# A change to a kernel

A Trainium2 kernel in raw Bass. Each change is traced through the code before it is run; then its result is given, and at the end why.

## The inputs

From the reference program:

~~~python
kernel_name = 'mk_sandwich_d1_jaxref_r4_e4b3e1'
~~~

The reference program's inputs, by name, type and shape:

~~~text
L0_attn_x: float32 [8, 512, 256]
L0_attn_W_qkv: float32 [768, 256]
L0_attn_W_o: float32 [256, 256]
L0_attn_W_LTM: float32 [16, 16, 16]
L0_attn_V_gs: float32 [16]
L0_attn_V_T0: float32 [16]
L0_attn_beta_tau: float32 [16]
L0_attn_beta_gm: float32 [16]
L0_attn_C_ch: float32 [16]
L0_attn_gamma: float32 [16]
L0_attn_alpha_ppd: float32 [1]
L0_attn_IC_threshold: float32 [1]
L0_ffn_W_fc: float32 [1024, 256]
L0_ffn_W_proj: float32 [256, 1024]
~~~

## The kernel

This version passes the check below. Parts that the changes do not touch are left out, as marked.

~~~python
from contextlib import ExitStack
import numpy as np
import concourse.bass as bass
from concourse import mybir
F32 = mybir.dt.float32
F32R = mybir.dt.float32r
BF16 = mybir.dt.bfloat16
ALU = mybir.AluOpType
ACT = mybir.ActivationFunctionType
AX = mybir.AxisListType
B, L, D, H, DK, F = 8, 512, 256, 16, 16, 1024
P = 128
# ... lines 13 to 19 left out
HS = SLOTS // HALVES
# ... lines 21 to 25 left out
STEPS, BETA, THRESHOLD = 5, 0.9, 1.0
def spike_count(y):
    mem, spikes = np.float32(0), 0
    for _ in range(STEPS):
# ... lines 30 to 33 left out
def spike_drives():
    out = []
    for k in range(1, STEPS + 1):
# ... lines 37 to 44 left out
def step_features(s):
    j = s % HS
    first = j // 2 + 8 * (j % 2)
    return s // HS, (first, first + 4)
def build(nc, x, w_qkv, w_o, w_fc, w_proj, w_ltm, head_params, shared_params, ident, head_mask, pick, out):
    ctx = ExitStack()
    with ctx:
# ... lines 52 to 89 left out
        tail_nmr = sb("tail_nmr", [P, TILES])
        passed = sb("passed", [P, TILES, D])
        total = {n: sb(f"total{n}", [P, TILES]) for n in (1, 4)}
        minus_mean = {4: sb("minus_mean4", [P, TILES])}
        minus_mean_x = [sb(f"minus_mean_x{i}", [P, TILES]) for i in range(3)]
        minus_half = sb("minus_half", [P, TILES])
        xa = sb("xa", [P, TILES, D])
        xf = sb("xf", [P, KT, L])
        xt = sb("xt", [P, 2, KT, L], F32R)
        kc = sb("kc", [P, L])
        ksq = sb("ksq", [P, L])
        kdev = sb("kdev", [P, TILES * HH])
        krd = sb("krd", [P, TILES * HH])
        krx = sb("krx", [P, TILES, DK, HH])
        kf = sb("kf", [P, L])
        qf = sb("qf", [P, HALVES, L])
        vf = sb("vf", [P, HALVES, L])
        vrep = sb("vrep", [P, NV, L])
        v_rows = nc.dram_tensor("v_rows", (2 * HALVES, P, L), F32, kind="Internal").ap()
        state = sb("state", [P, NS, 2, L])
        prod = sb("prod", [P, NZ, 2, L])
        yt = sb("yt", [P, HALVES, L])
        oo = sb("oo", [P, TILES, D])
        x1 = [sb(f"x1_{i}", [P, TILES, D]) for i in range(2)]
        x1f = sb("x1f", [P, KT, L])
        x1t = sb("x1t", [P, 2, KT, L], F32R)
        hr = sb("hr", [P, 2, L])
        ht = sb("ht", [P, FT, L])
        yf = sb("yf", [P, TILES, D])
        spk = sb("spk", [P, TILES, D])
        sign = sb("sign", [P, 2, STEPS, 2, D], BF16)
        drive_sb = sb("drive_sb", [P, STEPS])
        ident_b = sb("ident_b", [P, P], BF16)
        wfc_raw = ht[:, :, :].rearrange("p f l -> p (f l)")[:, 0:KT * F].rearrange("p (t n) -> p t n", t=KT)
        wqkv_raw = state[:, :, :, :].rearrange("p z i l -> p (z i l)")[:, 0:KT * 3 * D].rearrange(
            "p (t n) -> p t n", t=KT)
        p_u = [ps(f"p_u{i}", [P, L]) for i in range(NU)]
        p_k = ps("p_k", [P, L])
        p_y = ps("p_y", [P, L])
        p_a = ps("p_a", [P, L])
        p_c = [ps(f"p_c{i}", [P, L]) for i in range(2)]
        S = {name: sem(name) for name in """
            x_in wv_in wkq_in params_in tables_in weights_in again_in out_done
            setup_ready setup_exp wv_high wv_low wk_high wk_low wq_high wq_low wide_high wide_low
            halves_set ones_ready wv_mean wv_centred wkq_mean wkq_centred wide_mean wide_copied wide_centred wo_mean wo_centred tables_done setup_step
            n1_stats n1_sum n1_mean n1_var n1_dev n1_step n1_done  xt_turned xt_done xt_high xt_low
            k_proj k_sq k_var k_dev k_rdev k_spread k_scale k_done k_bank  v_proj v_done  q_proj q_done
            v_out hebb_done state_done prod_done sum_done y_done
            o_proj o_done n2_var n2_dev n2_step n2_done x1_done
            n3_var n3_dev n3_step n3_done  x1_turned x1t_done x1t_high x1t_low
            up_done relu_done h_done down_done yf_done
            sign_done count_done spk_done n4_stats n4_mean n4_var n4_dev n4_step n4_offset n4_done pool_step res_done
            tail_out tail_x1 tail_var2 tail_dev2 tail_var3 tail_dev3 tail_n3 tail_turned tail_high tail_low tail_up tail_relu tail_h
            tail_down tail_prod tail_var4 tail_dev4 tail_offset tail_norm4 tail_sum tail_res tail_step""".split()}
        v_in = [sem(f"v_in{i}") for i in range(NV)]
        def at(value):
            return max(value, 0) if isinstance(value, int) else value
        def run(iteration):
            iteration(0, True, False, False, True)
            iteration(1, True, True, False, True)
            iteration(2, True, True, True, True)
            for g in range(3, B - 1):
                iteration(g, True, True, True, True)
            iteration(B - 1, True, True, True, False)
        def tokens(u):
            return slice(u * P, (u + 1) * P)
        def heads_inside(a):
            return a.rearrange("(h e) n -> e h n", e=DK)
        def heads_first(w):
            return w.rearrange("p (c h e) -> p c h e", h=HH, e=DK)
        def heads_last(w):
            return w.rearrange("p (c e h) -> p c h e", h=HH, e=DK)
        def by_tile(a, b):
            return a[b * L:(b + 1) * L, :].rearrange("(u p) d -> p u d", p=P)
        LAST = B - 1
        def pair_cols(pair):
            return slice(2 * pair * P, 2 * (pair + 1) * P)
        def part(bank, i):
            return bank[:, i * D:(i + 1) * D]
        turn_bank = [p_a, p_y]
        TAIL_SET = {2: 1, 3: 2, 4: 1}
        up_bank = [p_u[2], p_k, p_u[0], p_u[1]]
        down_bank = [p_a, p_y, p_u[2], p_k]
        PASSES = ((0, 0), (0, 1), (1, 0))
        block = ctx.enter_context(nc.Block())
        @block.sync
        def _(sp):
            w_rows = w_qkv.rearrange("(t p) n -> p t n", p=P)
            sp.dma_start(xa[:, :, :], by_tile(x, 0)).then_inc(S["x_in"], 16)
            sp.dma_start(ident_sb[:, :], ident).then_inc(S["tables_in"], 16)
            sp.dma_start(wqkv_raw[:, :, 2 * D:3 * D], w_rows[:, :, 2 * D:3 * D]).then_inc(S["wv_in"], 16)
            sp.dma_start(wqkv_raw[:, :, 0:2 * D], w_rows[:, :, 0:2 * D]).then_inc(S["wkq_in"], 16)
            sp.dma_start(wfc_raw, w_fc.rearrange("(t p) n -> p t n", p=P)).then_inc(S["weights_in"], 16)
            sp.dma_start(wo_sb[:, :, :], w_o.rearrange("(t p) n -> p t n", p=P)).then_inc(S["weights_in"], 16)
            sp.dma_start(wproj_sb[:, :, :], w_proj.rearrange("(t p) n -> p t n", p=P)).then_inc(S["weights_in"], 16)
            def load_x(b):
                sp.wait_ge(S["xt_turned"], at(KT * b))
                sp.dma_start(xa[:, :, :], by_tile(x, b)).then_inc(S["x_in"], 16)
            def store_v(b, half):
                sp.wait_ge(S["v_done"], at(2 * b + half + 1))
                sp.dma_start(v_rows[(2 * b + half) % 4], vf[:, half, :]).then_inc(S["v_out"], 16)
            def spread_v(b, s):
                half, features = step_features(s)
                if s % HS == 0:
                    sp.wait_ge(S["v_out"], 16 * (2 * b + half + 1))
                for i, d in enumerate(features):
                    n = 2 * (SLOTS * b + s) + i
                    sp.wait_ge(S["hebb_done"], at(n - NV + 1))
                    rows = v_rows[(2 * b + half) % 4, d * HH:(d + 1) * HH, :]
                    sp.dma_start(vrep[:, n % NV, :], rows.unsqueeze(0).broadcast_to([DK, HH, L])).then_inc(
                        v_in[n % NV], 16)
            def store_out(b):
                sp.wait_ge(S["res_done"], at(b + 1))
                sp.dma_start(by_tile(out, b), x1[b % 2][:, :, :]).then_inc(S["out_done"], 16)
            def load_again(b):
                sp.wait_ge(S["out_done"], at(16 * (b - 1)))
                sp.dma_start(x1[b % 2][:, :, :], by_tile(x, b)).then_inc(S["again_in"], 16)
            load_x(1)
            store_v(0, 0)
            for g in range(B):
                for s in range(SLOTS):
                    spread_v(g, s)
                    if s == 4: store_v(g, 1)
                    if s == 2 and g >= 3: store_out(g - 3)
                    if s == 5 and g >= 1: load_again(g - 1)
                    if s == 6 and g == LAST:
                        sp.wait_ge(S["xt_turned"], KT * B)
                        sp.dma_start(xa[:, :, :], by_tile(x, LAST)).then_inc(S["again_in"], 16)
                    if s == 13 and g < B - 1: store_v(g + 1, 0)
                    if s == 12 and g < B - 2: load_x(g + 2)
            store_out(B - 3)
            store_out(B - 2)
            for u in range(TILES):
                if u < TILES - 1:
                    sp.wait_ge(S["tail_sum"], u + 1)
                else:
                    sp.wait_ge(S["tail_res"], 1)
                row = LAST * L + u * P
                sp.dma_start(out[row:row + P, :], xa[:, u, :]).then_inc(S["out_done"], 16)
            sp.wait_ge(S["out_done"], 16 * (LAST + TILES))
        @block.tensor
        def _(pe):
            def turn_x(b, t):
                pe.wait_ge(S["k_done"], at(2 * b))
                pe.wait_ge(S["xt_done"], at(KT * b + t))
                pe.wait_ge(S["n1_done"], at(TILES * (b + 1)))
                for u in range(TILES):
                    last = pe.transpose(p_a[:, tokens(u)], xa[:, u, t * P:(t + 1) * P], ident_sb[:, :])
                last.then_inc(S["xt_turned"], 1)
            def project(b, first_col, done, bank=p_a):
                for t in range(KT):
                    for i, j in PASSES:
                        last = pe.matmul(bank[:, :], wqkv_s[:, i, t, first_col:first_col + P], xt[:, j, t, :],
                                         start=(t == i == j == 0), stop=(t == KT - 1 and i == 1))
                last.then_inc(S[done], 1)
            def project_v(b, half):
                pe.wait_ge(S["xt_low"], at(KT * (b + 1)))
                pe.wait_ge(S["k_done"], at(2 * b + half))
                if half == 0: pe.wait_ge(S["x1t_done"], at(KT * (b - 1)))
                project(b, 2 * D + half * P, "v_proj")
            def project_k(b, half):
                pe.wait_ge(S["v_done"], at(2 * b + half + 1))
                project(b, D + half * P, "k_proj")
            def project_q(b, half):
                pe.wait_ge(S["k_dev"], at(2 * b + half + 1))
                project(b, half * P, "q_proj")
            def key_variance(b, half):
                pe.wait_ge(S["k_sq"], at(2 * b + half + 1))
                for u in range(TILES):
# ... lines 259 to 268 left out
            def sums(b, m):
# ... lines 270 to 275 left out
                if b == LAST and m == HS - 1:
                    pe.wait_ge(S["prod_done"], SLOTS * B - 1)
# ... lines 278 to 302 left out
            def count_spikes(b, pair):
                pe.wait_ge(S["sign_done"], at(2 * b + pair + 1))
                pe.wait_ge(S["yf_done"], at(TILES * b + 3 + pair))
                for j in range(STEPS):
                    last = pe.matmul(p_c[(pair + 1) % 2][:, :], ident_b[:, :], sign[:, pair, j, :, :],
                                     start=(j == 0), stop=(j == STEPS - 1))
                last.then_inc(S["count_done"], 1)
            def turn_x1(b, t):
                pe.wait_ge(S["n3_done"], at(TILES * (b + 1)))
                pe.wait_ge(S["k_done"], min(2 * (b + 2), 2 * B))
                pe.wait_ge(S["xt_done"], min(KT * (b + 3), KT * B))
# ... lines 314 to 347 left out
            def count_last():
                pe.wait_ge(S["sign_done"], 2 * (LAST - 1))
                pe.wait_ge(S["x1t_high"], KT * LAST)
                for j in range(STEPS):
                    last = pe.matmul(p_a[:, :], ident_b[:, :], sign[:, 1, j, :, :], start=(j == 0),
                                     stop=(j == STEPS - 1))
# ... lines 354 to 359 left out
            pe.wait_ge(S["wv_in"], 16)
            column_means(p_u[0][:, 0:D], wqkv_raw[:, :, 2 * D:3 * D], "wv_mean")
            pe.wait_ge(S["wkq_in"], 16)
            column_means(p_u[1][:, 0:2 * D], wqkv_raw[:, :, 0:2 * D], "wkq_mean")
            pe.wait_ge(S["tables_in"], 32)
# ... lines 365 to 375 left out
            def iteration(g, now, before, two_before, after):
                b, b1, b2 = g + 1, g - 1, g - 2
                for s in range(SLOTS):
                    if g == 0 and s == 1:
                        pe.wait_ge(S["weights_in"], 48)
# ... lines 381 to 389 left out
                    if before and s in (0, 1): sums(b1, 6 + s)
# ... lines 391 to 395 left out
                    if before and s == 2:
# ... lines 397 to 401 left out
                    if two_before and 3 <= s < 7: down(b2, s - 3, before)
# ... lines 403 to 407 left out
                    if two_before and s == 8: count_spikes(b2, 0)
                    if two_before and after and s == 10: count_spikes(b2, 1)
                    if before and s == 9:
                        turn_x1(b1, 0)
                        turn_x1(b1, 1)
                    if after and not before and s == 11: key_variance(b, 0)
                    if after and not before and s == 13: key_scale(b, 0)
                    if before and after:
# ... lines 416 to 437 left out
            def tail_out(pair):
                pe.wait_ge(S["y_done"], 2 * B)
# ... lines 440 to 480 left out
        def _(act):
            act.dma_start(wt[:, :], heads_inside(w_ltm)).then_inc(S["params_in"], 16)
            act.dma_start(hp[:, :, :].rearrange("p n t -> p (n t)"),
                          heads_inside(head_params.rearrange("p n t -> p (n t)"))).then_inc(S["params_in"], 16)
            act.dma_start(shp[:, :], shared_params).then_inc(S["params_in"], 16)
            act.dma_start(mask_sb[:, :], heads_inside(head_mask)).then_inc(S["tables_in"], 16)
            act.wait_ge(S["setup_ready"], 1)
            nc.scalar.activation(zt[:, :], absv[:, :], ACT.Exp, scale=-1.0).then_inc(S["setup_exp"], 1)
            def deviation(n, b):
                act.wait_ge(S[f"n{n}_var"], at(b + 1))
                eps = eps_sb[:, 0:1] if n < 4 else eps_sb[:, 2:3] if b == LAST - 1 else eps_sb[:, 1:2]
                nc.scalar.activation(dev[n - 1][:, :], squares[n][:, :], ACT.Sqrt, bias=eps, scale=1.0 / D).then_inc(
                    S[f"n{n}_dev"], 1)
            def total_x(b):
                act.wait_ge(S["x_in"], 16 * (b + 1))
                for u in range(TILES):
                    last = nc.scalar.activation(passed[:, u, :], xa[:, u, :], ACT.Identity, accum_out=total[1][:, u:u + 1])
# ... lines 498 to 501 left out
            def squares_x(b):
                act.wait_ge(S["n1_mean"], b + 1)
                for u in range(TILES):
                    last = nc.scalar.activation(passed[:, u, :], xa[:, u, :], ACT.Square, bias=minus_mean_x[b % 3][:, u:u + 1],
                                                accum_out=squares[1][:, u:u + 1])
                last.then_inc(S["n1_var"], 1)
            def norm(n, b, src, dst, used, count):
                act.wait_ge(S[f"n{n}_step"], at(b + 1))
                act.wait_ge(S[used], at(count))
# ... lines 511 to 518 left out
            def copy(src, dst, ready, count, done):
                act.wait_ge(S[ready], at(count))
                nc.scalar.copy(dst, src).then_inc(S[done], 1)
            def norm1(b):
                norm(1, b, xa, xa, "x_in", 16 * (b + 1))
# ... lines 524 to 544 left out
            def copy_key(b):
                act.wait_ge(S["hebb_done"], DK * (2 * b + 1))
                copy(kf[:, :], p_k[:, :], "k_done", 2 * b + 2, "k_bank")
            def copy_q(b, half):
                act.wait_ge(S["prod_done"], at(SLOTS * (b - 1) + HS * (half + 1)))
                copy(p_a[:, :], qf[:, half, :], "q_proj", 2 * b + half + 1, "q_done")
            def copy_y(b, half):
                act.wait_ge(S["o_proj"], at(2 * b))
                copy(p_y[:, :], yt[:, half, :], "sum_done", HS * b + 4 * (half + 1), "y_done")
            def copy_o(b, t):
                act.wait_ge(S["x1_turned"], at(KT * b))
                copy(p_c[(t + 1) % 2][:, :], oo[:, 2 * t:2 * t + 2, :].rearrange("p u d -> p (u d)"), "o_proj",
                     2 * b + t + 1, "o_done")
            def squares_o(b):
                act.wait_ge(S["o_done"], 2 * (b + 1))
                for u in range(TILES):
                    last = nc.scalar.activation(passed[:, u, :], oo[:, u, :], ACT.Square,
                                                accum_out=squares[2][:, u:u + 1])
                last.then_inc(S["n2_var"], 1)
            def squares_x1(b):
                act.wait_ge(S["n1_mean"], b + 1)
                act.wait_ge(S["x1_done"], b + 1)
                for u in range(TILES):
                    last = nc.scalar.activation(passed[:, u, :], x1[b % 2][:, u, :], ACT.Square,
                                                bias=minus_mean_x[b % 3][:, u:u + 1], accum_out=squares[3][:, u:u + 1])
                last.then_inc(S["n3_var"], 1)
            def copy_x1t(b, t):
                act.wait_ge(S["x1t_low"], at(KT * (b - 1) + t + 1))
                copy(p_a[:, :], x1f[:, t, :], "x1_turned", KT * b + t + 1, "x1t_done")
                copy(x1f[:, t, :], x1t[:, 0, t, :], "x1t_done", KT * b + t + 1, "x1t_high")
            def hidden(b, f):
                act.wait_ge(S["up_done"], at(FT * b + f + 1))
                act.wait_ge(S["h_done"], at(FT * b + f - 1))
                nc.scalar.activation(hr[:, f % 2, :], p_c[(f + 1) % 2][:, :], ACT.Relu).then_inc(S["relu_done"], 1)
                act.wait_ge(S["relu_done"], at(FT * b + f + 1))
                nc.scalar.activation(ht[:, f, :], hr[:, f % 2, :], ACT.Square).then_inc(S["h_done"], 1)
            def copy_count_last():
                act.wait_ge(S["res_done"], LAST - 2)
                copy(p_a[:, :], spk[:, 2:4, :].rearrange("p u d -> p (u d)"), "count_done", 2 * (LAST - 1), "spk_done")
# ... lines 584 to 596 stand in the diff
                     "count_done", 2 * b + pair + 1, "spk_done")
            def total_count(b, pair):
                act.wait_ge(S["res_done"], at(b))
                act.wait_ge(S["n4_offset"], at(b))
                act.wait_ge(S["count_done"], 2 * b + pair + 1)
                for i in range(2):
                    u = 2 * pair + i
                    last = nc.scalar.activation(spk[:, u, :], part(p_c[(pair + 1) % 2], i), ACT.Identity,
                                                accum_out=total[4][:, u:u + 1])
                last.then_inc(S["spk_done"], 1)
                act.wait_ge(S["spk_done"], 2 * b + pair + 1)
                tiles = slice(2 * pair, 2 * pair + 2)
                nc.scalar.activation(minus_mean[4][:, tiles], total[4][:, tiles], ACT.Identity, scale=-1.0 / D).then_inc(
                    S["n4_mean"], 1)
            def squares_count(b, pair):
                act.wait_ge(S["n4_mean"], 2 * b + pair + 1)
                for u in (2 * pair, 2 * pair + 1):
                    last = nc.scalar.activation(passed[:, u, :], spk[:, u, :], ACT.Square, bias=minus_mean[4][:, u:u + 1],
                                                accum_out=squares[4][:, u:u + 1])
                if pair == 1: last.then_inc(S["n4_var"], 1)
            def centre_out():
                act.wait_ge(S["wo_mean"], 1)
                for half in range(HALVES):
                    last = nc.scalar.activation(wo_sb[:, half, :], wo_sb[:, half, :], ACT.Identity,
                                                bias=osum[:, half:half + 1])
                last.then_inc(S["wo_centred"], 1)
            act.wait_ge(S["n1_var"], 1)
            nc.scalar.activation(dev[0][:, :], moments[0][:, :, 1], ACT.Sqrt, bias=eps_sb[:, 0:1]).then_inc(S["n1_dev"], 1)
            nc.scalar.activation(minus_mean_x[0][:, :], moments[0][:, :, 0], ACT.Identity, scale=-1.0).then_inc(
                S["n1_mean"], 1)
            norm1(0)
            act.wait_ge(S["wv_centred"], 1)
            nc.scalar.copy(wqkv_s[:, 0, :, 2 * D:3 * D], wqkv_raw[:, :, 2 * D:3 * D]).then_inc(S["wv_high"], 1)
            copy_xt(0, 0)
            copy_xt(0, 1)
            act.wait_ge(S["wkq_centred"], 1)
            for t in range(KT):
                last = nc.scalar.copy(heads_last(wqkv_s[:, 0, t, D:2 * D]), heads_first(wqkv_raw[:, t, D:2 * D]))
            last.then_inc(S["wk_high"], 1)
# ... lines 636 to 643 left out
            nc.scalar.activation(ret[:, :], goc[:, :], ACT.Exp, scale=-1.0)
            nc.scalar.activation(signm[:, :], marg[:, :], ACT.Tanh).then_inc(S["setup_exp"], 1)
            copy(p_c[1][:, :], qf[:, 0, :], "q_proj", 1, "q_done")
            def iteration(g, now, before, two_before, after):
                b, b1, b2 = g + 1, g - 1, g - 2
                for s in range(SLOTS):
                    if g == 0 and s in (3, 4):
                        copy(p_c[s - 3][:, :], hr[:, s - 3, :], "wide_mean", s - 2, "wide_copied")
                    if g == 0 and s == 9:
                        act.wait_ge(S["wide_centred"], 2)
                        nc.scalar.copy(wfc_s[:, 0, :, :], wfc_raw).then_inc(S["wide_high"], 1)
                    if g == 0 and s == 15: centre_out()
                    if s == 0:
                        if after: total_x(b)
                        if now: copy_v(g, 1)
                        if two_before:
                            hidden(b2, 6)
                            hidden(b2, 7)
                    if s == 1:
                        if now: square_k(g, 1)
                    if s == 2:
                        if before: copy_y(b1, 1)
                        if now: key_deviation(g, 1)
                        if after:
                            squares_x(b)
                            deviation(1, b)
                    if s == 3:
                        if before:
                            copy_o(b1, 0)
                            copy_o(b1, 1)
                        if now: copy_q(g, 1)
                        if before:
                            squares_o(b1)
                            deviation(2, b1)
                    if s == 4:
                        if now: spread_k(g, 1)
                        if after: norm1(b)
                        if two_before: copy_yf(b2, 0)
                    if s == 5:
# ... lines 683 to 697 stand in the diff
                        if before: norm(3, b1, x1[b1 % 2], oo, "x1_done", b1 + 1)
                    if s == 9:
                        if two_before and after: total_count(b2, 0)
                        if two_before and not after: copy_count(b2, 0)
                        if before:
                            copy_x1t(b1, 0)
                            copy_x1t(b1, 1)
                        if two_before: signs(b2, 1)
                        if two_before and after: squares_count(b2, 0)
                    if s == 10:
                        if after: copy_v(b, 0)
                        if two_before and after:
                            total_count(b2, 1)
                            squares_count(b2, 1)
                        if not after:
                            hidden(b1, 0)
                            hidden(b1, 1)
                    if s == 11:
                        if now: copy_y(g, 0)
                        if after: square_k(b, 0)
                        if two_before and after: deviation(4, b2)
                        if before and after: hidden(b1, 0)
                        if after: key_deviation(b, 0)
                        if before and after: hidden(b1, 1)
                        if before: hidden(b1, 2)
                        if not after: hidden(b1, 3)
                    if s == 12 and not after:
                        hidden(b1, 4)
                        hidden(b1, 5)
                    if s == 13:
                        if after:
                            copy_q(b, 0)
                            spread_k(b, 0)
                        if before and after:
                            hidden(b1, 3)
                            hidden(b1, 4)
                        if not after:
                            hidden(b1, 6)
                            hidden(b1, 7)
                            copy_count_last()
                    if s == 14 and two_before and after: norm4(b2)
                    if before and after and s == 15: hidden(b1, 5)
# ... lines 740 to 742 left out
            def tail_deviation(n, first, count, number):
                act.wait_ge(S[f"tail_var{n}"], number)
                tiles = slice(first, first + count)
# ... lines 746 to 763 left out
            deviation(4, LAST - 2)
# ... lines 765 to 776 left out
            deviation(4, LAST - 1)
# ... lines 778 to 782 left out
        def _(dve):
# ... lines 784 to 789 left out
            def statistics(n, b, src, ready, count):
                dve.wait_ge(S[ready], at(count))
# ... lines 792 to 801 left out
            def scales(n, b):
                dve.wait_ge(S[f"n{n}_dev"], at(b + 1))
                dve.wait_ge(S[f"n{n}_done"], at(TILES * b))
                v.reciprocal(rdev[n - 1][:, :], dev[n - 1][:, :]).then_inc(S[f"n{n}_step"], 1)
            def mean_out():
                dve.wait_ge(S["weights_in"], 48)
# ... lines 808 to 839 left out
            v.memset(eps_sb[:, 1:2], LN_EPS * (2 * STEPS) ** 2)
            v.memset(eps_sb[:, 2:3], LN_EPS * STEPS ** 2)
            for j in range(STEPS):
# ... lines 843 to 847 left out
            dve.wait_ge(S["params_in"], 48)
# ... lines 849 to 855 left out
            statistics(1, 0, xa, "x_in", 16)
            moments_of(1, 0)
            scales(1, 0)
# ... lines 859 to 868 left out
            dve.wait_ge(S["tables_in"], 32)
            dve.wait_ge(S["wkq_in"], 16)
# ... lines 871 to 901 left out
            step(v.scalar_tensor_tensor(sp_v[:, :], vn[:, :], 0.0, t2[:, :], ALU.max, ALU.add))
            step(v.reciprocal(rch[:, :], hp[:, 4, :]))
            for half in range(HALVES):
                hs = slice(half * DK, (half + 1) * DK)
                step(v.tensor_scalar(t0[:, hs], sp_v[:, hs], hp[:, 2, half:half + 1], None, ALU.mult))
                v.tensor_scalar(goc[:, hs], t0[:, hs], rch[:, half:half + 1], None, ALU.mult)
                last = v.tensor_scalar(marg[:, hs], t0[:, hs], shp[:, 1:2], shp[:, 0:1], ALU.subtract, ALU.mult)
            last.then_inc(S["setup_ready"], 1)
            key_reciprocal(0, 0)
            step(v.tensor_scalar(t1[:, :], zt[:, :], 1.0, None, ALU.add))
            step(v.reciprocal(t1[:, :], t1[:, :]))
            step(v.scalar_tensor_tensor(t2[:, :], vn[:, :], 0.0, zt[:, :], ALU.is_ge, ALU.max))
            step(v.tensor_tensor(t1[:, :], t1[:, :], t2[:, :], ALU.mult))
            norm_k(0, 0)
            dve.wait_ge(S["setup_exp"], 2)
            def tables():
                for half in range(HALVES):
                    hs = slice(half * DK, (half + 1) * DK)
                    step(v.scalar_tensor_tensor(t0[:, hs], sp_v[:, hs], hp[:, 3, half:half + 1], t1[:, hs], ALU.mult,
                                                ALU.mult))
                for half in range(HALVES):
                    hs = slice(half * DK, (half + 1) * DK)
                    step(v.scalar_tensor_tensor(coef[:, hs], signm[:, hs], hp[:, 5, half:half + 1], t0[:, hs], ALU.mult,
                                                ALU.mult))
                mask = mask_sb[:, :].unsqueeze(1)
                for half in range(HALVES):
                    hs = slice(half * DK, (half + 1) * DK)
                    v.tensor_tensor(wblk[:, half, :, :], mask.broadcast_to([P, DK, HH]),
                                    wt[:, hs].unsqueeze(2).broadcast_to([P, DK, HH]), ALU.mult)
                    for dl in range(4):
                        by_group = coef[:, hs].rearrange("p (g l) -> p g l", g=GRP)[:, :, dl]
                        last = v.tensor_tensor(summer[:, half, dl, :, dl * HH:(dl + 1) * HH],
                                               mask.broadcast_to([P, GRP, HH]),
                                               by_group.unsqueeze(2).broadcast_to([P, GRP, HH]), ALU.mult)
                last.then_inc(S["tables_done"], 1)
            def iteration(g, now, before, two_before, after):
                b, b1, b2 = g + 1, g - 1, g - 2
                for s in range(SLOTS):
                    first = s % HS == 0
# ... lines 941 to 956 stand in the diff
                    if after and s == 15: norm_k(b, 0)
            run(iteration)
            tail_steps = [0]
            def tail_step(ins):
                tail_steps[0] += 1
                ins.then_inc(S["tail_step"], 1)
                dve.wait_ge(S["tail_step"], tail_steps[0])
            def tail_moments(n, first, count, srcs):
                k = TAIL_SET[n]
                for u, src in zip(range(first, first + count), srcs):
                    last = v.bn_stats(stats[k][:, u, :], src)
                tail_step(last)
                for u in range(first, first + count):
                    last = v.bn_aggr(moments[k][:, u, :], stats[k][:, u, :])
                last.then_inc(S[f"tail_var{n}"], 1)
            def tail_reciprocal(n, first, count, number):
                dve.wait_ge(S[f"tail_dev{n}"], number)
                tiles = slice(first, first + count)
                k = TAIL_SET[n]
                tail_step(v.reciprocal(rdev[k][:, tiles], dev[k][:, tiles]))
            def tail_attention_moments(pair):
                dve.wait_ge(S["tail_out"], pair + 1)
                dve.wait_ge(S["n2_var"], LAST)
                tail_moments(2, 2 * pair, 2, [part(p_u[pair], i) for i in range(2)])
            def tail_attention(pair):
                dve.wait_ge(S["n2_done"], TILES * LAST)
                tail_reciprocal(2, 2 * pair, 2, pair + 1)
                dve.wait_ge(S["again_in"], 16 * B)
                for i in range(2):
                    u = 2 * pair + i
                    last = v.scalar_tensor_tensor(xa[:, u, :], part(p_u[pair], i), rdev[1][:, u:u + 1],
                                                  xa[:, u, :], ALU.mult, ALU.add)
                last.then_inc(S["tail_x1"], 1)
                dve.wait_ge(S["tail_x1"], pair + 1)
                dve.wait_ge(S["n3_var"], LAST)
                tail_moments(3, 2 * pair, 2, [xa[:, 2 * pair + i, :] for i in range(2)])
            def tail_norm3(pair):
                dve.wait_ge(S["n3_done"], TILES * LAST)
                tail_reciprocal(3, 2 * pair, 2, pair + 1)
                dve.wait_ge(S["x1_turned"], KT * LAST)
                for u in (2 * pair, 2 * pair + 1):
                    last = v.tensor_scalar(oo[:, u, :], xa[:, u, :], rdev[2][:, u:u + 1], None, ALU.mult)
                last.then_inc(S["tail_n3"], 1)
            def tail_low(pair):
                dve.wait_ge(S["tail_high"], pair + 1)
                dve.wait_ge(S["up_done"], FT * LAST)
                v.tensor_tensor(x1t[:, 1, :, pair_cols(pair)],
                                turn_bank[pair][:, :].rearrange("p (t l) -> p t l", t=KT),
                                x1t[:, 0, :, pair_cols(pair)].bitcast(F32), ALU.subtract).then_inc(S["tail_low"], 1)
            def tail_square(n):
                dve.wait_ge(S["tail_relu"], n + 1)
                dve.wait_ge(S["down_done"], TILES * LAST)
                v.tensor_tensor(ht[:, n, :], up_bank[n % 4][:, :], hr[:, n % 2, :], ALU.mult).then_inc(S["tail_h"], 1)
            def last_read():
                dve.wait_ge(S["state_done"], 2 * SLOTS * B)
                dve.wait_ge(S["sum_done"], HS * LAST + HS - 2)
                dve.wait_ge(S["q_done"], 2 * B)
                s = SLOTS - 1
                v.tensor_tensor(prod[:, s % NZ, :, :], state[:, s % NS, :, :],
                                qf[:, s // HS, :].unsqueeze(1).broadcast_to([P, 2, L]), ALU.mult).then_inc(
                    S["tail_prod"], 1)
            def count_rest(pair, j):
                tiles = slice(2 * pair, 2 * pair + 2)
                if j == 0:
                    dve.wait_ge(S["yf_done"], TILES * (LAST - 1) + 2 * (pair + 1))
                    dve.wait_ge(S["res_done"], LAST - 1)
                    tail_step(v.tensor_scalar(spk[:, tiles, :], yf[:, tiles, :], DRIVES[0], None, ALU.is_gt))
                    return
                last = v.scalar_tensor_tensor(spk[:, tiles, :], yf[:, tiles, :], DRIVES[j], spk[:, tiles, :], ALU.is_gt,
                                              ALU.add)
                if j < STEPS - 1:
# ... lines 1028 to 1030 left out
            def tail_count(u):
# ... lines 1032 to 1034 left out
                for j in range(1, STEPS):
                    tail_step(v.scalar_tensor_tensor(yf[:, u, :], drive, DRIVES[j], yf[:, u, :], ALU.is_gt, ALU.add))
            def tail_spikes(u):
# ... lines 1038 to 1043 left out
                else:
                    tail_step(v.tensor_scalar(yf[:, u, :], yf[:, u, :], mean, scale, ALU.subtract, ALU.mult))
                    v.tensor_tensor(xa[:, u, :], xa[:, u, :], yf[:, u, :], ALU.add).then_inc(S["tail_res"], 1)
# ... lines 1047 to 1049 left out
            scales(4, LAST - 2)
# ... lines 1051 to 1058 left out
            for j in range(STEPS):
                count_rest(0, j)
            for n in range(FT):
                tail_square(n)
                if n < STEPS: count_rest(1, n)
            statistics(4, LAST - 1, spk, "spk_done", 2 * LAST)
            tail_count(0)
            scales(4, LAST - 1)
# ... lines 1067 to 1071 left out
        def _(pool):
# ... lines 1073 to 1081 left out
            def add_attention(b):
                pool.wait_ge(S["n2_done"], at(TILES * (b + 1)))
                pool.wait_ge(S["again_in"], at(16 * (b + 1)))
                p.tensor_tensor(x1[b % 2][:, :, :], x1[b % 2][:, :, :], oo[:, :, :], ALU.add).then_inc(S["x1_done"], 1)
# ... lines 1086 to 1088 left out
            def rest(value, high, low, ready, count, done):
                pool.wait_ge(S[ready], at(count))
# ... lines 1091 to 1103 left out
                pool.wait_ge(S["n4_stats"], b - LAST + 3)
                pool.wait_ge(S[f"n{n}_dev"], at(b))
                means = [stats[n - 1][:, :, i] for i in (1, 4)]
                sums = [stats[n - 1][:, :, i] for i in (2, 5)]
                if n == 4:
                    p.tensor_tensor(twice_mean[:, :], means[0], means[1], ALU.add)
                p.tensor_tensor(squares[n][:, :], sums[0], sums[1], ALU.add)
                step(p.tensor_tensor(spread[n][:, :], means[0], means[1], ALU.subtract))
                step(p.tensor_tensor(spread[n][:, :], spread[n][:, :], eight[:, :], ALU.mult))
                step(p.tensor_tensor(spread[n][:, :], spread[n][:, :], spread[n][:, :], ALU.mult))
                p.tensor_tensor(squares[n][:, :], squares[n][:, :], spread[n][:, :], ALU.add).then_inc(S[f"n{n}_var"], 1)
            def spike_offsets(b):
                pool.wait_ge(S["n4_step"], at(b + 1))
                pool.wait_ge(S["n4_done"], at(TILES * b))
                if b < LAST - 2:
                    p.tensor_tensor(nmr[:, :], minus_mean[4][:, :], rdev[3][:, :], ALU.mult).then_inc(S["n4_offset"], 1)
                    return
                step(p.tensor_tensor(twice_mean[:, :], twice_mean[:, :], minus_half[:, :], ALU.mult))
                p.tensor_tensor(nmr[:, :], twice_mean[:, :], rdev[3][:, :], ALU.mult).then_inc(S["n4_offset"], 1)
            pool.wait_ge(S["halves_set"], 1)
            low_x(0, 0)
            low_x(0, 1)
            def centre_wide(part):
                cols = slice(part * L, (part + 1) * L)
                pool.wait_ge(S["wide_copied"], part + 1)
                p.tensor_tensor(wfc_raw[:, :, cols], wfc_raw[:, :, cols],
                                hr[:, part, :].unsqueeze(1).broadcast_to([P, KT, L]), ALU.subtract).then_inc(
                    S["wide_centred"], 1)
            def low_wide(t, part):
                cols = slice(part * L, (part + 1) * L)
                rest(wfc_raw[:, t, cols], wfc_s[:, 0, t, cols], wfc_s[:, 1, t, cols], "wide_high", 1, "wide_low")
            def iteration(g, now, before, two_before, after):
                b, b1, b2 = g + 1, g - 1, g - 2
                for s in range(SLOTS):
                    if two_before and after and s == 14: spike_offsets(b2)
                    if not after and s == 9:
                        low_x1(b1, 0)
                        low_x1(b1, 1)
                    if s > 0 and now: read(g, s - 1)
# ... lines 1143 to 1149 stand in the diff
                        low_x1(b1, 1)
                    if two_before and after and s == 15: add_feed_forward(b2)
            run(iteration)
            for b in (LAST - 2, LAST - 1):
                moments_of(4, b)
                spike_offsets(b)
                add_feed_forward(b)
            for u in range(TILES - 1):
                pool.wait_ge(S["tail_norm4"], u + 1)
                p.tensor_tensor(xa[:, u, :], xa[:, u, :], yf[:, u, :], ALU.add).then_inc(S["tail_sum"], 1)
def constants():
    ident = np.eye(P, dtype=np.float32)
    head_of = np.arange(P) // DK
    head_mask = (head_of[:, None] == np.arange(HH)[None, :]).astype(np.float32)
    pick = np.zeros((P, DK, P), np.float32)
    for d in range(DK):
        pick[d * HH + head_of, d, np.arange(P)] = 1.0
    return ident, head_mask, pick
def kernel(**inputs):
    import concourse.bacc as _bacc
    from concourse import mybir as _mybir
    from concourse.bass_utils import run_bass_kernel_spmd as _run
    a = {k: np.asarray(v) for k, v in inputs.items()}
    def by_value_feature(w):
        return w.reshape(HALVES, HH, DK, -1).transpose(0, 2, 1, 3).reshape(D, -1)
    w_qkv = a["L0_attn_W_qkv"]
    w_qkv = np.concatenate([w_qkv[:2 * D], by_value_feature(w_qkv[2 * D:])]).T
    w_o = by_value_feature(a["L0_attn_W_o"].T)
    w_ltm = a["L0_attn_W_LTM"].reshape(HALVES, HH, DK, DK).transpose(1, 3, 0, 2).reshape(P, HALVES * DK)
    names = ["V_gs", "V_T0", "beta_tau", "beta_gm", "C_ch", "gamma"]
    by_head = np.stack([a["L0_attn_" + n].reshape(HALVES, HH).T for n in names], 1)
    head_params = np.repeat(by_head, DK, 0)
    shared = np.broadcast_to(np.concatenate([a["L0_attn_alpha_ppd"], a["L0_attn_IC_threshold"]])[None], (P, 2))
    ident, head_mask, pick = constants()
    given = {
        "x": a["L0_attn_x"].reshape(B * L, D), "w_qkv": w_qkv, "w_o": w_o, "w_fc": a["L0_ffn_W_fc"].T,
        "w_proj": a["L0_ffn_W_proj"].T, "w_ltm": w_ltm, "head_params": head_params, "shared_params": shared,
        "ident": ident, "head_mask": head_mask, "pick": pick,
    }
# ... lines 1189 to 1195 left out
    out = nc.dram_tensor("out", (B * L, D), _mybir.dt.float32, kind="ExternalOutput").ap()
    build(nc, *args, out)
    r = _run(nc, [arrays], core_ids=[0])
    return r.results[0]["out"].reshape(B, L, D)
~~~

## The check

Each version is built for the chip and then run in the instruction-level simulator with its race detector on. The run must end, and the outputs must be finite and agree with the reference within bounds. A version can fail by a data race, a semaphore race, a deadlock, NaN or inf, wrong values, a read of memory that it has not written, or a refusal by the build. The simulator fills memory that was never written with NaN and refuses most reads of bytes that still belong to an earlier tile.

## Change 1, to the kernel above

~~~diff
--- before.py
+++ after.py
@@ -584,13 +584,13 @@
             def copy_yf(b, u):
                 act.wait_ge(S["sign_done"], at(2 * (b - 1) + u // 2 + 1))
                 copy(p_c[(u + 1) % 2][:, 0:D], yf[:, u, :], "down_done", TILES * b + u + 1, "yf_done")
-            def signs(b, pair):
+            def signs(b, pair, first=0, count=STEPS):
                 act.wait_ge(S["yf_done"], at(TILES * b + 2 * (pair + 1)))
                 act.wait_ge(S["count_done"], at(2 * (b - 1) + pair + 1))
-                for j in range(STEPS):
+                for j in range(first, first + count):
                     last = nc.scalar.activation(sign[:, pair, j, :, :], yf[:, 2 * pair:2 * pair + 2, :], ACT.Sign,
                                                 bias=drive_sb[:, j:j + 1], scale=BELOW_ONE)
-                last.then_inc(S["sign_done"], 1)
+                if first + count == STEPS: last.then_inc(S["sign_done"], 1)
             def copy_count(b, pair):
                 act.wait_ge(S["res_done"], at(b))
                 copy(p_c[(pair + 1) % 2][:, :], spk[:, 2 * pair:2 * pair + 2, :].rearrange("p u d -> p (u d)"),
@@ -683,15 +683,16 @@
                         if before: norm(2, b1, oo, oo, "x1_done", b1)
                         if two_before:
                             copy_yf(b2, 1)
-                            signs(b2, 0)
+                            signs(b2, 0, 0, 1)
                     if s == 6:
+                        if before:
+                            squares_x1(b1)
+                            deviation(3, b1)
                         if two_before: copy_yf(b2, 2)
                     if s == 7:
                         if now: copy_key(g)
-                        if before:
-                            squares_x1(b1)
-                            deviation(3, b1)
                         if after: copy_xt(b, 0)
+                        if two_before: signs(b2, 0, 1, 4)
                     if s == 8:
                         if after: copy_xt(b, 1)
                         if two_before: copy_yf(b2, 3)
@@ -941,16 +942,16 @@
                     if now and not first: hebbian(g, s, 0)
                     if s > 0 and now: scan(g, s - 1, 1)
                     if s == 0 and before: scan(b1, SLOTS - 1, 1)
-                    if before and s == 8: scales(3, b1)
                     if now:
                         if first: hebbian(g, s, 0)
                         hebbian(g, s, 1)
                         scan(g, s, 0)
                     if g == 0 and s == 1: tables()
-                    if after and s == 3: scales(1, b)
                     if now and s == 4: key_reciprocal(g, 1)
+                    if after and s == 4: scales(1, b)
                     if before and s == 5: scales(2, b1)
                     if now and s == 6: norm_k(g, 1)
+                    if before and s == 8: scales(3, b1)
                     if two_before and after and s == 13: scales(4, b2)
                     if g == 0 and s == 13: mean_out()
                     if after and s == 13: key_reciprocal(b, 0)
@@ -1143,7 +1144,7 @@
                     if g == 0 and s in (5, 6): centre_wide(s - 5)
                     if g == 0 and 10 <= s < 14: low_wide((s - 10) // 2, s % 2)
                     if s == 0 and before: read(b1, SLOTS - 1)
-                    if before and s == 6: add_attention(b1)
+                    if before and s == 5: add_attention(b1)
                     if after and s in (7, 9): low_x(b, (s - 7) // 2)
                     if before and after and s == 10:
                         low_x1(b1, 0)
~~~

### Trace

1. The hunks in the diff's order:
 - `signs` takes `first, count`; `sign_done` rises only when `first + count == STEPS`. It touches `sign`, `yf`, `yf_done`, `count_done`, `sign_done`.
 - ACT s=5: `signs(b2, 0)` becomes `signs(b2, 0, 0, 1)`.
 - ACT s=6: `squares_x1(b1)` and `deviation(3, b1)` arrive from s=7, ahead of `copy_yf(b2, 2)`. They touch `passed`, `squares[3]`, `dev[2]`, `n3_var`, `n3_dev`.
 - ACT s=7: `signs(b2, 0, 1, 4)` arrives after `copy_xt(b, 0)`.
 - DVE: `scales(3, b1)` moves behind the `hebbian`/`scan` calls of s=8; `scales(1, b)` moves from s=3 to s=4, behind `key_reciprocal`.
 - Pool: `add_attention(b1)` moves from s=6 to s=5.

2. Does `sign_done` still count two per batch? Pair 0: the call (0,1) gives 0+1=1, no increment; the call (1,4) gives 5, one increment. Pair 1 keeps its defaults 0 and 5, one increment. For batch 0 the count is 1 after ACT s=7 and 2 after s=9. `j` runs 0, then 1,2,3,4: all five slots of `sign[:, 0]` are written. The increment sits on j=4, and the Trainium skill states that ScalarE's queue is strict FIFO, so j=0 issued at s=5 lies ahead of it. `count_spikes(b, 0)` waits `2 * b + pair + 1` = 2b+1, which the j=4 increment reaches. No slot is read early.

3. Can `yf` be overwritten between the two halves? They read `yf[:, 0:2, :]`. Between them stands `copy_yf(b2, 2)`, which writes `yf[:, 2, :]`. Its wait is 2(b-1)+2 = 2b, both pairs of the previous batch, so it does not need the now later pair 0 of this batch. `copy_yf(b2, 3)` at s=8 waits for the same 2b. The next writers of tiles 0 and 1 are `copy_yf(b+1, 0)` and `copy_yf(b+1, 1)`, waiting 2b+1. As for `sign`, both calls wait `count_done` at 2(b-1)+1, after the PE has read the previous contents. Closed.

4. Does the later `sign_done` make a cycle with PE? `count_spikes(b2, 0)` at PE s=8 now needs ACT s=7, hence `copy_key(g)` and `copy_xt(b, 0)`. `copy_key` needs `hebb_done` 16(2g+1), which is DVE through s=7, and `k_done` 2g+2. `copy_xt(b, 0)` needs `turn_x(b, 0)`. The call sites of `turn_x` and `key_scale(g, 1)` are left out. The printed facts narrow them: `turn_x1(b1, 0)` at PE s=9 waits `n3_done`, produced by ACT s=8, behind `copy_xt(b, 0)`; so `turn_x(b, 0)` precedes that call. It is also needed at g=0, where `before` is False, so it cannot depend only on the block `if before and after:` that follows the count. The omitted lines 403 to 407 stand ahead of the count even in slot 8. Nothing printed puts the turn behind the count; a little uncertainty stays.

5. Can ACT at s=6 block for ever on `x1_done`? `squares_x1(b1)` waits `x1_done` b1+1, from pool `add_attention` at s=5. That waits `n2_done` 4(b1+1), from ACT `norm(2, b1...)` at s=5, ahead of the s=6 wait. `norm` waits `n2_step`, from DVE `scales(2, b1)` at s=5, after `scan(g, 5, 0)`. What does that scan need from pool? `NS` is not printed, but `wqkv_raw` takes KT·3·D = 1536 floats of NS·1024, so NS is at least 2; slot 5 then needs at most read(g,3). Pool issues `read(g, 4)` before `add_attention` at s=5, so read(g,3) is ahead. `read(g, 4)` itself needs `scan(g, 4, 1)`, which DVE issues in s=5 before `scales(2)`. No loop.

6. The other wait of `add_attention` is `again_in` 16(b1+1). At g=1 this is 16: `load_again(0)` at SP s=5 waits `at(-16)` = 0. At g=3 it is 48: `load_again(2)` waits `out_done` 16, from `store_out(0)` at s=2, on `res_done` 1, which pool issues in iteration 2 at s=15. At g=7 it is 112 from `load_again(6)`. There SP also issues the `xa` load on `again_in` at s=6; SP does not wait for pool between them, so the set of increments facing this wait is unchanged by moving it. SP's `spread_v(g, 5)` waits for Hebbian counts, not for any pool read after the add.

7. Do the moved squares read or write something unsettled? `x1[b1 % 2]` is covered by `x1_done`, and `minus_mean_x[b1 % 3]` by `n1_mean`; total_x(g+1) uses (g+1)%3, differing from (g-1)%3. `passed` is written as scratch on ACT. `dev[2]` is read by the previous `scales(3)`; ACT's previous `norm(3)` waited for its `n3_step`, so the overwrite is ordered. `oo` is read by `add_attention` and rewritten by `norm(3)`, which waits `x1_done`. Operands are unchanged.

8. `scales(3, b1)` now follows slot 8's Hebbian work. That could require `k_bank` from ACT s=7, rows from SP s=8 (stored at s=4), and reads up to g,6, which pool issues in s=7 before `low_x(b, 0)`. ACT's `norm(3)` waits for `n3_step` only at s=8, after `copy_key`. PE's wait for `n3_done` comes at s=9. `n3_dev` comes from ACT s=6, so the scale finds its input.

9. `scales(1, b)` at s=4: ACT's `norm1(b)` already stands behind `spread_k(g, 1)`, which consumes `key_reciprocal(g, 1)` at DVE s=4. The normalisation was therefore already behind DVE's slot-4 scan, and the new place adds only the position after that reciprocal. `n1_dev` comes from ACT s=2. At g=0 the same holds; at g=7 `after` is False and no call is made.

10. PSUM: `count_spikes(b,0)` writes `p_c[1]`, guarded by `yf_done` 4b+3, i.e. `copy_yf(2)`; being later only widens the gap. `down(b2, 3)` fills `p_c[0]`, last read by `copy_yf(1)` at ACT s=5, unmoved. The tail's `count_last` waits `sign_done` 2(LAST-1) = 12, six batches of two, reached.

11. Weighing: no count changes and every moved producer stays ahead of its consumer. The riskiest new access is PE's read of `sign[:, 0]` after the split, closed by `if first + count == STEPS: last.then_inc(S["sign_done"], 1)`; the remaining doubt is a cycle through the unprinted `turn_x` site. The forecast is a pass.

Verdict before the run: it passes the check (chance of passing: 88 in 100).

### Result

The version failed with a semaphore race.

~~~text
SemaphoreRace: Pool (I-6816) waits for semaphore $106 again_in >= 112, which can be met by SP (I-615) (incremented it to 112) and also by SP (I-621) (incremented it to 128): on hardware the wait may pass after either.
~~~

## Trying a fix

Pool's wait for `again_in >= 112` is the one in `add_attention(6)`, 16 * (6 + 1), made at g=7. SP's I-615 is `load_again(6)` at s=5, which takes the count to 112; I-621 is the `xa` load at s=6, which takes it to 128. Between them SP waits only for `hebb_done` and `xt_turned`, neither of which implies that Pool's wait has passed or that I-615 has landed. Increments of I-621 can therefore stand in for missing ones of I-615. The line `if before and s == 5: add_attention(b1)` moved this wait and set the report off; the printed lines order the last load in neither place, so the move likely exposed the gap. A repair can order I-621 after the wait or after the 112 counted. An SP wait for 112 supplies the latter without holding SP for Pool's work.

~~~diff
--- before.py
+++ after.py
@@ -215,4 +215,5 @@
                     if s == 6 and g == LAST:
                         sp.wait_ge(S["xt_turned"], KT * B)
+                        sp.wait_ge(S["again_in"], 16 * LAST)
                         sp.dma_start(xa[:, :, :], by_tile(x, LAST)).then_inc(S["again_in"], 16)
                     if s == 13 and g < B - 1: store_v(g + 1, 0)
~~~

SP now issues the `xa` load only after all seven earlier loads have raised `again_in` to 16 * 7 = 112, so its own 16 follow every increment that Pool counts. The new wait depends only on DMAs already issued, so it closes no cycle, and the final total stays 128 for `tail_attention`. It holds back the following `spread_v` calls, which changes timing but no order. A second fault hidden behind this message is the main remaining risk. Chance of passing: 85 in 100.

The patched version passed the check.

The run confirms that holding the `xa` load behind a count of 112 removes the race; it was not run on a chip. The patch cures the fault and keeps the whole change. It gives up the overlap of that load with `load_again(6)`. The forecast's "changes timing but no order" is false: the `xa` load and SP's transfers from `spread_v(7, 7)` on now follow the landing of `load_again(6)`.

## Why change 1 failed

For a wait for at least a count, an increment that the wait did not count is safe when it is ordered after the wait or after the increments that the wait counted. From `load_again(2)` on, the earlier loads get such an order from their `out_done` wait: `load_again(6)` itself needs `res_done` 5, which Pool raises after `add_attention(5)`. `load_again(1)` waits for 0 there, but SP issues it after `store_v(2, 0)`, whose `v_done` count comes from `copy_v(2, 0)`, behind ACT's wait for `x1_done` 1.

The unmoved call likely passed because `read(g, 5)` precedes it. That read presumably needs `scan(g, 5, 1)`, which DVE issues after `hebbian(g, 6, 0)`, fed by rows that SP issues after `load_again`. At s=5, `read(g, 4)` reaches only slot 5, whose rows are issued before it. The wait bodies are left out, and a later row's arrival would prove the load's landing only on the DMA engines where the row's DMA posts its increments.

A chip could be harmed: the Trainium skill's DMA page says that two in-flight DMAs sharing a semaphore can meet a threshold with part of the first missing, so `x1[0]` could be added stale. It also denies completion in queue order.

The trace in hindsight. Step 6 went wrong. It set both increments beside the wait, then said "SP does not wait for pool between them, so the set of increments facing this wait is unchanged by moving it". The missing wait is the hazard itself. The step also took it that moving the wait could not change what precedes it. The printed orders, `hebbian(g, s, 0)` before `scan(g, s - 1, 1)` on DVE and the spread before `load_again` on SP, suggest, with the wait bodies left out, that at s=6 Pool stands behind the issue of `load_again(6)` and at s=5 it need not. The step asked whether the value would be reached, which is a deadlock question.

Step 11 therefore named the wrong riskiest access: `sign[:, 0]` instead of `again_in`. Its claim that no count changes is true, but it does not settle which increments can meet a wait. The patched version passed with the moved `add_attention` in place, so no second fault showed.

To carry over. When a wait moves earlier past other work, list every increment of its semaphore that it does not count and find what holds each back until the wait has passed or the counted increments have landed, especially a last load that shares the semaphore but not the usual gate.
